# A change to a kernel

A Trainium2 kernel in raw Bass. Each change is traced through the code before it is run; then its result is given, and at the end why.

## The inputs

From the reference program:

~~~python
kernel_name = 'mk_adaln_d1_jaxref_r4_04c994'
~~~

The reference program's inputs, by name, type and shape:

~~~text
L0_attn_hidden_states: float32 [4, 512, 512]
L0_attn_Wq: float32 [512, 384]
L0_attn_Wk: float32 [512, 384]
L0_attn_Wv: float32 [512, 768]
L0_attn_Wa: float32 [512, 6]
L0_attn_Wb: float32 [512, 6]
L0_attn_Wg: float32 [512, 768]
L0_attn_Wo: float32 [768, 512]
L0_attn_conv_wq: float32 [384, 4]
L0_attn_conv_wk: float32 [384, 4]
L0_attn_conv_wv: float32 [768, 4]
L0_attn_A_log: float32 [6]
L0_attn_dt_bias: float32 [6]
L0_attn_norm_weight: float32 [128]
L0_ffn_w_gate: float32 [2048, 512]
L0_ffn_w_up: float32 [2048, 512]
L0_ffn_w_down: float32 [512, 2048]
L0_c: float32 [4, 512]
L0_wmod: float32 [512, 3072]
~~~

## The kernel

This version passes the check below. Parts that the changes do not touch are left out, as marked.

~~~python
import numpy as np
import concourse.bass as bass
from concourse import mybir
NB, SEQ, D, H, DK, DV, FF = 4, 512, 512, 6, 64, 128, 2048
NS = SEQ // 128
HEADS = [0, 2, 4, 1, 3, 5]
EPS = 1e-5
NT1 = 19
CONSTS = ["ident", "SG", "LE", "CH0", "CH1", "BO", "ON", "EP"]
def constants():
    i = np.arange(128)
    r, c = i[:, None], i[None, :]
    same = (r // 64) == (c // 64)
    m = {
        "ident": r == c,
        "SG": (r > c) & same,
        "LE": (r <= c) & same,
        "CH0": (r < 64) & (c >= 0),
        "CH1": (r >= 64) & (c >= 0),
        "BO": same,
        "ON": np.full((128, 128), 1.0 / 128),
        "EP": np.full((128, 128), EPS * DK),
# ... lines 23 to 31 left out
class Eng:
    def __init__(self, sem, serial=False):
        self.sem, self.n, self.q, self.seen, self.serial = sem, 0, [], {}, serial
    def wait(self, *toks):
        for t in toks:
            if t is None:
                continue
            if isinstance(t, (list, tuple)) and t and isinstance(t[0], (list, tuple)):
                self.wait(*t)
                continue
            if not t:
                continue
            sem, v = t
            if self.seen.get(id(sem), 0) < v:
                self.seen[id(sem)] = v
                self.q.append(lambda e, sem=sem, v=v: e.wait_ge(sem, v))
    def op(self, fn, *waits, inc=True):
        self.wait(*waits)
        if self.serial:
            self.wait((self.sem, self.n))
        if not inc:
            self.q.append(fn)
            return None
        self.n += 1
        self.q.append(lambda e: fn(e).then_inc(self.sem, 1))
        return (self.sem, self.n)
    def run(self, e):
        for f in self.q:
            f(e)
class Slot:
    def __init__(self, sem):
        self.sem, self.n = sem, 0
    def start(self, eng, out, in_, *waits):
        eng.wait(*waits)
        self.n += 16
        eng.q.append(lambda e: e.dma_start(out, in_).then_inc(self.sem, 16))
        return (self.sem, self.n)
class Ring:
    def __init__(self, n):
        self.n, self.i, self.free = n, -1, [[] for _ in range(n)]
    def take(self):
        self.i = (self.i + 1) % self.n
        return self.i, self.free[self.i]
def build(nc, x, W1, cw, dtb, alog, nw, Wo, cT, wmod, wg, cst, out):
    f32, f32r = mybir.dt.float32, mybir.dt.float32r
    ALU, ACT = mybir.AluOpType, mybir.ActivationFunctionType
    names = [0]
    def at(off, shape, dt=f32):
        names[0] += 1
        n = 4
        for s in shape[1:]:
            n *= s
        assert off % 32 == 0 and off + n <= 229216, (off, n)
        return nc.alloc_sbuf_tensor_at(f"t{names[0]}", shape, dt, offset=off)
    class Map:
        def __init__(self, base):
            self.p = base
        def new(self, shape, dt=f32):
            n = 4
            for s in shape[1:]:
                n *= s
            t = at(self.p, shape, dt)
            self.p += (n + 31) // 32 * 32
            return t
    scrU = nc.dram_tensor("scrU", (16, 128, 15, 128), f32).ap()
    scrA = nc.dram_tensor("scrA", (NS, 96, 32, 32), f32).ap()
    scrP = nc.dram_tensor("scrP", (NS, 96, 32, 32), f32).ap()
    scrX = nc.dram_tensor("scrX", (16, 128, D), f32).ap()
    M = Map(16384)
    NC_ = len(CONSTS) * 128
    cs = M.new([128, NC_ + 512 + 8])
    C = {n: cs[:, i * 128:(i + 1) * 128] for i, n in enumerate(CONSTS)}
    sel = cs[0:4, NC_:NC_ + 512]
    epsc, onec = cs[:, NC_ + 512:NC_ + 513], cs[:, NC_ + 513:NC_ + 514]
    ident = C["ident"]
    cwt = M.new([128, 12, 4])
    nwt = M.new([128, 1])
# ... lines 109 to 111 left out
    g, nbeta, beta, nbg = (M.new([128, 16, H]) for _ in range(4))
    EX = M.new([128, NS, 4, 24])
    GC = M.new([128, NS, 2, NB, 3])
    mv, rs = M.new([128, 16, 2]), M.new([128, 16])
    st6 = M.new([128, 2, 6])
    kT = M.new([128, 3, NB * SEQ])
    P = M.new([128, NS, 24, 128])
    top = M.p
    A_ = Map(top)
    Hhi, Hlo = A_.new([128, 4, NB * SEQ], f32r), A_.new([128, 4, NB * SEQ], f32r)
    a_after_h = A_.p
# ... lines 123 to 125 left out
    Y = [A_.new([128, SEQ]) for _ in range(2)]
    O = [A_.new([128, SEQ]) for _ in range(3)]
    Am = A_.new([128, NS, 24, 32])
    GMT = A_.new([128, H, 128])
    EV = A_.new([128, H, 128])
# ... lines 131 to 135 left out
    p_off = top - NS * 24 * 128 * 4
    S_ = Map(p_off)
    wm = [S_.new([128, 4, 512]) for _ in range(2)]
    modn = S_.new([4, 6, 512])
    X = [S_.new([128, D]) for _ in range(3)]
    XN = [S_.new([128, D]) for _ in range(2)]
    HF = [S_.new([128, 4, 128]) for _ in range(2)]
# ... lines 143 to 147 left out
    WH, WL = Whi + Wearly[0:2], Wlo + Wearly[2:4]
# ... lines 149 to 153 left out
    B_ = Map(top)
    S = B_.new([128, NB * 3, 128])
    Sg = B_.new([128, 3, 128])
    U = [B_.new([128, 15, 128]) for _ in range(2)]
    GMb, Eb = B_.new([128, H, 128]), B_.new([128, H, 128])
    Kbg, Kd, Qg = B_.new([128, 3, 2, 64]), [B_.new([128, 3, 2, 64]) for _ in range(2)], B_.new([128, 3, 2, 64])
    Vb = [B_.new([128, H, 128]) for _ in range(2)]
    QgT, WT = [B_.new([128, 3, 128]) for _ in range(2)], [B_.new([128, 3, 128]) for _ in range(2)]
    PAn, PAT = B_.new([128, H, 128]), [B_.new([128, H, 128]) for _ in range(2)]
    dl = B_.new([128, H, 128])
    O2, Q2, R, OZ = B_.new([128, H, 128]), B_.new([128, 3, 128]), B_.new([128, H, 128]), B_.new([128, H, 128])
    XB = [B_.new([128, D]) for _ in range(2)]
    YB = [B_.new([128, D]) for _ in range(2)]
    Wot = B_.new([128, H, D])
    gaB = B_.new([128, NB, D])
    assert B_.p <= 229216, B_.p
    c0 = Map(p_off - 3 * NB * SEQ * 4)
    yacc = c0.new([128, 16, D])
    gbB = c0.new([128, NB, D])
    XC = [c0.new([128, D]) for _ in range(2)]
    XNC = [c0.new([128, D]) for _ in range(2)]
    hfc_off = c0.p
    HFC = [c0.new([128, 4, 128]) for _ in range(2)]
    XC += [at(hfc_off + i * 2048, [128, D]) for i in range(2)]
    SI = [c0.new([128, 512]) for _ in range(2)]
    XF = [at(c0.p + i * 2048, [128, D]) for i in range(4)]
    FH = [c0.new([128, 512], f32r) for _ in range(4)]
    FL = [c0.new([128, 512], f32r) for _ in range(4)]
    assert c0.p <= top, (c0.p, top)
    GF = at(a_after_h, [128, 512])
    C_ = Map(229216 - 9 * 6144)
    assert a_after_h + 2048 <= C_.p
    Gb = [C_.new([128, 3, 512], f32r) for _ in range(5)]
    assert C_.p >= B_.p, (C_.p, B_.p)
    Graw = C_.new([128, 3, 512])
    Gb += [C_.new([128, 3, 512], f32r) for _ in range(3)]
    Ghi, Glo = [Gb[5], Gb[7], Gb[0], Gb[2]], [Gb[6], Gb[4], Gb[1], Gb[3]]
    PSt = nc.alloc_psum_tensor("ps", [128, 8, 512], f32)
    def bank(i):
        return PSt[:, i, :]
    def pair(i):
        return PSt[:, 2 * i:2 * i + 2, 0:384].rearrange("p a (m t) -> p a m t", m=3)
    def heads(t):
        return t.rearrange("p (a m) t -> p a m t", a=2)
    nsem = [0]
    def sem():
        nsem[0] += 1
        return nc.alloc_semaphore(f"s{nsem[0]}")
    PE, V, SC, SY = (Eng(sem()) for _ in range(4))
    G = Eng(sem(), serial=True)
    def slots(n):
        return [Slot(sem()) for _ in range(n)]
    def bc(ap, axis, shape):
        return ap.unsqueeze(axis).broadcast_to(shape)
    def mm(o, l, r, start, stop, last=False, *waits):
        return PE.op(lambda e: e.matmul(o, l, r, start=start, stop=stop, skip_group_check=True), *waits, inc=last)
    def mm3(o, lh, ll, rh, rl, first, stop, last=False):
        mm(o, lh, rh, first, False)
        mm(o, ll, rh, False, False)
        return mm(o, lh, rl, False, stop, last)
    def tr(o, i, idn, last=False, *waits):
        return PE.op(lambda e: e.transpose(o, i, idn), *waits, inc=last)
    def act(o, i, f, *waits, **k):
        return SC.op(lambda e: e.activation(o, i, f, **k), *waits)
    def tt(E, o, a, b, op, *waits):
        return E.op(lambda e: e.tensor_tensor(o, a, b, op), *waits)
    def ts(E, o, a, s1, s2, o1, o2, *waits):
        if s2 is None:
            return E.op(lambda e: e.tensor_scalar(o, a, s1, None, o1), *waits)
        return E.op(lambda e: e.tensor_scalar(o, a, s1, s2, o1, o2), *waits)
    def stt(o, a, s, b, o1, o2, *waits):
        return V.op(lambda e: e.scalar_tensor_tensor(o, a, s, b, o1, o2), *waits)
    def cp(E, o, i, *waits):
        return E.op(lambda e: e.tensor_copy(o, i), *waits)
    SC.q.append(lambda e: e.preload_act_table_set("silu_and_others"))
# ... lines 229 to 231 left out
    def load_x(u):
        s, b = u // 4, u % 4
        r, free = x_ring.take()
        return r, x_slots[r].start(SY, X[r][:, :], x[b, s * 128:(s + 1) * 128, :], free)
# ... lines 236 to 243 left out
    def load_mod(i):
        r, free = wm_ring.take()
        t_wm.append((r, wm_slots[r].start(SY, wm[r][:, :, :], wmod[:, :, i * 512:(i + 1) * 512], free)))
# ... lines 247 to 251 left out
    t_nw = k_nw.start(SY, nwt[:, :], nw)
# ... lines 253 to 255 left out
    WSEQ = [0, 1, 2, 3] + [4 + n for n in tiles]
# ... lines 257 to 259 left out
    def load_w(j):
        r, free = w_ring.take()
        return r, w_slots[r].start(SY, Wraw[r][:, :, :], W1[WSEQ[j]], free)
# ... lines 263 to 266 left out
    bfree = [[] for _ in range(8)]
    def split_w(j, ld):
        r, t = ld
        h, free = wh_ring.take()
        a = act(WH[h][:, :, :], Wraw[r][:, :, :], ACT.Copy, t, free)
        b = tt(V, WL[h][:, :, :], Wraw[r][:, :, :], WH[h][:, :, :].bitcast(f32), ALU.subtract, a, free)
        w_ring.free[r] = [b]
        return h, b
    def mod_rows(i):
        r, t = t_wm[i]
        bk = 6 + i % 2
        PE.wait(t, t_silu, bfree[bk])
        for k in range(4):
            tk = mm(bank(bk)[0:4, :], cTt[:, k, :], wm[r][:, k, :], k == 0, k == 3, k == 3)
        wm_ring.free[r] = [tk]
# ... lines 282 to 285 left out
        bfree[bk] = [tm]
        return tm
    def mod_cols(i, dst, tm):
        PE.wait(tm, t_id, bfree[6])
        for k in range(4):
            tk = tr(bank(6)[:, k * 4:k * 4 + 4], modn[:, i, k * 128:(k + 1) * 128], ident[0:4, 0:4], k == 3)
        t = cp(V, modT[:, dst, :, :].rearrange("p k b -> p (k b)"), bank(6)[:, 0:16], tk)
        bfree[6] = [t]
        return t
# ... lines 295 to 297 left out
    def rstd(u, src, t_src):
        n = u % 2
        a = V.op(lambda e: e.bn_stats(st6[:, n, :], src), t_src, st_free[n])
        a = V.op(lambda e: e.bn_aggr(mv[:, u, :], st6[:, n, :]), a)
        st_free[n] = [a]
        l = act(rs[:, u:u + 1], mv[:, u, 1:2], ACT.Ln, a, bias=epsc)
        return act(rs[:, u:u + 1], rs[:, u:u + 1], ACT.Exp, l, scale=-0.5)
    def norms(us, src, stats, XNs, HFs, i_sh, i_sc, t_mod, ring, base, res):
        N, st = len(us), {}
# ... lines 307 to 350 left out
    def src_x(n):
        r, t = xl[n]
        rd = []
        x_ring.free[r] = rd
        return X[r][:, :], t, rd
# ... lines 356 to 358 left out
    def norm_x():
        for n, _ in enumerate(norms(order, src_x, True, XN, HF, 0, 1, t_m, n_ring, 4, t_hn)):
            if 3 <= n + 2 < 16:
                xl.append(load_x(order[n + 2]))
            yield
# ... lines 364 to 368 left out
    for _ in range(6):
# ... lines 370 to 372 left out
    def late_mods(early):
        tms = early + [mod_rows(4), mod_rows(5)]
        t_sb, t_cb = mod_cols(3, 2, tms[1]), mod_cols(4, 3, tms[2])
        for n, i in ((0, 2), (1, 5)):
            src = modn[:, i, :]
            a = stt(gnat[:, n, :], src, -1.0, src, ALU.mult, ALU.max, tms[i - 2])
            a = ts(V, gnat[:, n, :], gnat[:, n, :], 0.25, None, ALU.max, None, a)
            c_ = ts(V, sgn[:, n, :], src, 0.0, 2.0, ALU.is_ge, ALU.mult, a)
            c_ = ts(V, sgn[:, n, :], sgn[:, n, :], -1.0, None, ALU.add, None, c_)
            t = tt(V, gnat[:, n, :], gnat[:, n, :], sgn[:, n, :], ALU.mult, c_)
        return t_sb, t_cb, t
    pr = Ring(4)
    def project(h, tw, b):
        i, free = pr.take()
        PE.wait(free, tw, t_hn[12 + b])
        c = slice(b * SEQ, (b + 1) * SEQ)
        for k in range(4):
            t = mm3(bank(i), WH[h][:, k, :], WL[h][:, k, :], Hhi[:, k, c], Hlo[:, k, c], k == 0, k == 3, k == 3)
        return i, t
    y_ring, o_ring = Ring(2), Ring(3)
    o_slots = slots(3)
    def conv(i, t, j, dst=None, between=lambda: None):
        y, free = y_ring.take() if dst is None else (None, [])
        p, yy = bank(i), Y[y] if dst is None else dst
        w = lambda n: cwt[:, j, n:n + 1]
        a = act(yy[:, :], p, ACT.Copy, t, free, t_cw, scale=w(3))
        for n in (2, 1, 0):
            d = 3 - n
            a = stt(yy[:, d:SEQ], p[:, 0:SEQ - d], w(n), yy[:, d:SEQ], ALU.mult, ALU.add, a)
            between()
        pr.free[i] = [a]
        return y, a
    t_scrU = {}
    def store_unit(o, t, tile, b):
        dst = scrU.rearrange("(s b) p j t -> b j p s t", b=4)[b, tile]
        src = O[o][:, :].rearrange("p (s t) -> p s t", s=4)
        tk = o_slots[o].start(SY, dst, src, t)
        o_ring.free[o] = [tk]
        t_scrU[(tile, b)] = tk
    def next_w(j):
        got_w = split_w(j, wl[j])
        if j + 2 < NT1:
            wl.append(load_w(j + 2))
        return got_w
# ... lines 417 to 433 left out
    wh_ring.free = [[t], [t]]
    SQ = [at(w_off, [128, 3, SEQ]), at(w_off + 6144, [128, 3, SEQ])]
# ... lines 436 to 443 left out
    bfree[7] = [t_z]
# ... lines 445 to 459 left out
    def k_square(b):
        kk = kT[:, :, b * SEQ:(b + 1) * SEQ]
        a = act(kk, kk, ACT.Silu, [t_k[(m, b)] for m in range(3)])
        t_sq[b] = tt(G, SQ[b % 2][:, :, :], kk, kk, ALU.mult, a, sq_free[b % 2])
# ... lines 464 to 487 left out
    pairs = Ring(2)
    pairs.free = [[bfree[4], bfree[5], n_ring.free], [bfree[6], bfree[7]]]
    def pfree(i, t):
        pairs.free[i] = [t]
# ... lines 492 to 496 left out
    t_ex, a_out, t_pz, din, t_P = {}, {}, {}, {}, {}
    gms = [GMT, EV, Ab[0], Ab[1]]
    gm_free, ev_free = [], []
    def decay_mult(u, GMx, free_gm):
        return tt(V, GMx[:, :, :], bc(C["SG"], 1, [128, H, 128]), bc(g[:, u, :], 2, [128, H, 128]), ALU.mult,
                  t_g, t_cst, free_gm)
    def decay_exp(a, GMx, Ex, free_e):
        p, free = pairs.take()
        PE.wait(a, free)
        for par in range(2):
            t = mm(PSt[:, 4 + 2 * p + par, 0:384], C["LE"], GMx[:, 3 * par:3 * par + 3, :], True, True, par == 1)
        e = act(heads(Ex), pair(2 + p), ACT.Exp, t, free_e)
        pfree(p, e)
        return t, e
    def sums(s):
        p, free = pairs.take()
# ... lines 513 to 520 left out
        for par in range(2):
# ... lines 522 to 526 left out
        t_ex[s] = w
    def inverse_1(s):
# ... lines 529 to 534 left out
        gm = [decay_mult(s * 4 + b, gms[b], gf[b]) for b in range(4)]
        yield
        SC.q.append(lambda e: e.preload_act_table_set("natural_log_exp_and_others"))
        E = []
# ... lines 539 to 542 left out
        ab_ring.free = [[t], [t]]
# ... lines 544 to 643 left out
    def begin(slot):
        for l, lane in enumerate(lanes):
            if running[l] is None and lane and lane[0][0] <= slot:
                running[l] = lane.pop(0)
            left[l] = running[l][1] if running[l] else 0
    def side(l, n=99):
        while running[l] and left[l] and n:
            left[l] -= 1
            n -= 1
            if next(running[l][2], "end") == "end":
                running[l] = None
                if lanes[l] and lanes[l][0][0] <= slot:
                    running[l] = lanes[l].pop(0)
                    left[l] += 1
# ... lines 658 to 685 left out
            side(l)
    t_sb, t_cb, t_gn = mods["sb"], mods["cb"], mods["gn"]
    SC.q.append(lambda e: e.preload_act_table_set("natural_log_exp_and_others"))
    p_ready = [t_P[(3, 3)], (V.sem, V.n), (PE.sem, PE.n), (SC.sem, SC.n), (G.sem, G.n)]
    stores = [t_scrU[k] for k in t_scrU]
    allA = p_ready + [o_ring.free]
    t_wo = slots(1)[0].start(SY, Wot[:, :, :], Wo, allA, stores)
    u_slots, u_ring = slots(2), Ring(2)
    xb_slots, xb_ring = slots(2), Ring(2)
    PE.wait(allA)
    V.wait(allA)
    SC.wait(allA)
    G.wait(allA)
    t_s0 = V.op(lambda e: e.memset(S[:, :, :], 0.0))
    t_d0 = V.op(lambda e: e.memset(dl[:, :, :], 0.0))
    def gate_rows(n, dst):
        for b in range(NB):
            p, free = pairs.take()
            bk = bank(4 + 2 * p)
            t = mm(bk, sel[:, b * 128:(b + 1) * 128], gnat[:, n, :], True, True, True, free, t_gn)
            a = act(dst[:, b, :], bk, ACT.Copy, t)
            pfree(p, a)
        return a
    t_ga = gate_rows(0, gaB)
    t_wo = act(Wot[:, :, :], Wot[:, :, :], ACT.Copy, t_wo, t_nw, scale=nwt[:, 0:1])
    gmb_free, eb_free, kbg_free, qg_free, pan_free = [], [], [], [], []
    r2 = {n: Ring(2) for n in ("Kd", "Vb", "QgT", "WT", "PAT")}
    dfree, ofree = [bfree[0], bfree[1], pr.free[0], pr.free[1]], [bfree[2], bfree[3], pr.free[2], pr.free[3]]
    t_S, S_read = {}, {}
    for b in range(4):
        t_S[b] = t_s0
    def load_u(u):
        r, free = u_ring.take()
        return r, u_slots[r].start(SY, U[r][:, :, :], scrU[u], allA, stores, free)
    ul = [load_u(0), load_u(1)]
    got = {}
    def prep(u):
        nonlocal gmb_free, eb_free, kbg_free, qg_free, pan_free
        s, b = u // 4, u % 4
        r, t_u = ul[u]
        col = slice(b * SEQ + s * 128, b * SEQ + s * 128 + 128)
        sc_ = lambda ap: bc(ap.rearrange("p (a m) -> p m a", a=2), 3, [128, 3, 2, 64])
        ex = lambda n: EX[:, s, n, b * 6:b * 6 + 6]
        q3 = lambda bk: bk[:, 0:384].rearrange("p (m a t) -> p m a t", m=3, a=2)
        o = {"r": r, "t_u": t_u}
        p, free = pairs.take()
        PE.wait(free, t_u)
        for m in range(3):
            tr(bank(4 + 2 * p)[:, m * 128:m * 128 + 128], kT[:, m, col], ident)
        for m in range(3):
            t = tr(bank(5 + 2 * p)[:, m * 128:m * 128 + 128], U[r][:, m, :], ident, m == 2)
        n_, free = r2["Kd"].take()
        o["Kd"] = n_
        o["t_kbg"] = tt(V, Kbg[:, :, :, :], q3(bank(4 + 2 * p)), sc_(nbg[:, u, :]), ALU.mult, t, kbg_free)
        o["t_kd"] = tt(V, Kd[n_][:, :, :, :], q3(bank(4 + 2 * p)), sc_(ex(1)), ALU.mult, free)
        t_qg = tt(V, Qg[:, :, :, :], q3(bank(5 + 2 * p)), sc_(ex(0)), ALU.mult, qg_free)
        pfree(p, t_qg)
        yield
        p, free = pairs.take()
        PE.wait(free)
        for h_ in range(6):
            t = tr(PSt[:, 4 + 2 * p + h_ // 3, (h_ % 3) * 128:(h_ % 3) * 128 + 128], U[r][:, 3 + h_, :], ident, h_ == 5)
        n_, free = r2["Vb"].take()
        o["Vb"] = n_
        o["t_vb"] = tt(V, heads(Vb[n_][:, :, :]), pair(2 + p),
                       bc(beta[:, u, :].rearrange("p (a m) -> p a m", a=2), 3, [128, 2, 3, 128]), ALU.mult, t, free)
        pfree(p, o["t_vb"])
        yield
        gm, e = decay_exp(decay_mult(u, GMb, gmb_free), GMb, Eb[:, :, :], eb_free)
        gmb_free = [gm]
        yield
        p, free = pairs.take()
        PE.wait(free, t_qg, o["t_kbg"], t_P[(s, b)])
        for m in range(3):
            t1 = tr(bank(4 + 2 * p)[:, m * 128:m * 128 + 128], Qg[:, m, :, :].rearrange("p a t -> p (a t)"), ident)
        for m in range(3):
            for par in range(2):
                t = mm(PSt[64 * par:64 * par + 64, 5 + 2 * p, m * 128:m * 128 + 128], Kbg[:, m, par, :],
                       P[:, s, b * 6 + par * 3 + m, :], True, True, m == 2 and par == 1)
        kbg_free, qg_free = [t], [t]
        n_, free = r2["QgT"].take()
        o["QgT"] = n_
        act(QgT[n_][:, :, :].rearrange("p m t -> p (m t)"), bank(4 + 2 * p)[:, 0:384], ACT.Copy, t, free)
        n_, free = r2["WT"].take()
        o["WT"] = n_
        o["t_wt"] = act(WT[n_][:, :, :].rearrange("p m t -> p (m t)"), bank(5 + 2 * p)[:, 0:384], ACT.Copy, free)
        pfree(p, o["t_wt"])
        yield
        p, free = pairs.take()
        PE.wait(free)
        for m in range(3):
            for par in range(2):
                q = slice(64 * par, 64 * par + 64)
                t = mm(PSt[:, 4 + 2 * p + par, m * 128:m * 128 + 128], U[r][q, m, :], kT[q, m, col], True, True,
                       m == 2 and par == 1)
        a = tt(V, heads(PAn[:, :, :]), pair(2 + p), heads(Eb[:, :, :]), ALU.mult, t, e, pan_free)
        pfree(p, a)
        eb_free = [a]
        p, free = pairs.take()
        PE.wait(free, a)
        for h_ in range(6):
            t = tr(PSt[:, 4 + 2 * p + h_ // 3, (h_ % 3) * 128:(h_ % 3) * 128 + 128], PAn[:, h_, :], ident, h_ == 5)
        pan_free = [t]
        n_, free = r2["PAT"].take()
        o["PAT"] = n_
        le = C["LE"].unsqueeze(1).unsqueeze(1).broadcast_to([128, 2, 3, 128])
        o["t_pat"] = tt(V, heads(PAT[n_][:, :, :]), pair(2 + p), le, ALU.mult, t, free)
        pfree(p, o["t_pat"])
        got[u] = o
        yield
    dl_w = [[t_d0], [t_d0]]
    dl_r = [[], []]
    sg_free = []
    def rec(u):
        nonlocal dfree, ofree, sg_free
        s, b = u // 4, u % 4
        o = got[u]
        kd, vb, qg, wt, pa = Kd[o["Kd"]], Vb[o["Vb"]], QgT[o["QgT"]], WT[o["WT"]], PAT[o["PAT"]]
        PE.wait(dfree, o["t_vb"], t_P[(s, b)], o["t_wt"])
        for m in range(3):
            for par in range(2):
                h_ = par * 3 + m
                mm(PSt[:, par, m * 128:m * 128 + 128], P[:, s, b * 6 + h_, :], vb[:, h_, :], m == 0, True)
        for c in range(2):
            q = slice(64 * c, 64 * c + 64)
            PE.wait(t_S[b])
            for m in range(3):
                for par in range(2):
                    w = slice(64 * par, 64 * par + 64)
                    t = mm(PSt[q, par, m * 128:m * 128 + 128], wt[w, m, q], S[w, b * 3 + m, :], False, True,
                           m == 2 and par == 1)
            t_dl = act(heads(dl[:, :, :])[q], pair(0)[q], ACT.Copy, t, dl_w[c], dl_r[0], dl_r[1])
            gcv = GC[:, s, c, b, :]
            t_sg = tt(G, Sg[:, :, :], S[:, b * 3:b * 3 + 3, :], bc(gcv, 2, [128, 3, 128]), ALU.mult, t_S[b], sg_free,
                      t_ex[s])
            if c == 0:
                PE.wait(ofree)
            for m in range(3):
                for par in range(2):
                    w = slice(64 * par, 64 * par + 64)
                    t_o1 = mm(PSt[:, 2 + par, m * 128 + 64 * c:m * 128 + 64 * c + 64], S[w, b * 3 + m, :],
                              qg[w, m, q], c == 0 and m == 0, True, m == 2 and par == 1)
            yield
            p, free = pairs.take()
            PE.wait(free, t_dl, o["t_kd"], o["t_pat"])
            for m in range(3):
                for par in range(2):
                    w = slice(64 * par, 64 * par + 64)
                    t_s = mm(PSt[w, 4 + 2 * p, m * 128:m * 128 + 128], kd[q, m, par, :], dl[q, par * 3 + m, :],
                             True, True, m == 2 and par == 1)
            a = tt(V, S[:, b * 3:b * 3 + 3, :], Sg[:, :, :],
                   bank(4 + 2 * p)[:, 0:384].rearrange("p (m t) -> p m t", m=3), ALU.add, t_s, t_sg, t_o1)
            t_S[b] = a
            sg_free = [a]
            pfree(p, a)
            for m in range(3):
                for par in range(2):
                    h_ = par * 3 + m
                    t_o = mm(PSt[:, 2 + par, m * 128 + 64 * c:m * 128 + 64 * c + 64], dl[:, h_, :], pa[:, h_, q],
                             False, True, m == 2 and par == 1)
            dl_r[c] = [t_o]
            yield
        dfree = [t_dl]
        o["t_o"] = t_o
        r2["Kd"].free[o["Kd"]] = [t_o]
        r2["Vb"].free[o["Vb"]] = [t_o]
        r2["QgT"].free[o["QgT"]] = [t_o]
        r2["WT"].free[o["WT"]] = [t_o]
        r2["PAT"].free[o["PAT"]] = [t_o]
    o2_free, q2_free, oz_free = [], [], []
    rr_free = []
    x1_slots, x1_ring = slots(2), Ring(2)
    xbl = {}
    def load_xb(u):
        s, b = u // 4, u % 4
        r, free = xb_ring.take()
        xbl[u] = (r, xb_slots[r].start(SY, XB[r][:, :], x[b, s * 128:(s + 1) * 128, :], allA, free))
    load_xb(0)
    load_xb(1)
    t_x1 = {}
    ho = lambda t: t[:, :, :].rearrange("p (a m) t -> p a (m t)", a=2)
    def post(u):
        nonlocal ofree, o2_free, q2_free, oz_free, rr_free
        s, b = u // 4, u % 4
        o = got[u]
        r = o["r"]
        op = PSt[:, 2:4, 0:384]
        a = act(ho(O2), op, ACT.Square, o["t_o"], o2_free)
        q = tt(G, Q2[:, :, :], U[r][:, 0:3, :], U[r][:, 0:3, :], ALU.mult, o["t_u"], q2_free)
        p, free = pairs.take()
        PE.wait(free, a, q)
        for par in range(2):
            mm(PSt[:, 4 + 2 * p + par, 0:384], C["ON"], O2[:, 3 * par:3 * par + 3, :], True, False)
        for par in range(2):
            w = slice(64 * par, 64 * par + 64)
            t = mm(PSt[:, 4 + 2 * p + par, 0:384], C["EP"][w, :], Q2[w, :, :], False, True, par == 1)
        o2_free, q2_free = [t], [t]
        a = act(ho(R), PSt[:, 4 + 2 * p:6 + 2 * p, 0:384], ACT.Ln, t, rr_free)
        pfree(p, a)
        a = act(R[:, :, :], R[:, :, :], ACT.Exp, a, scale=-0.5)
        a = tt(V, ho(OZ), op, ho(R), ALU.mult, a, oz_free)
        ofree = [a]
        rr_free = [a]
        a = tt(G, OZ[:, :, :], OZ[:, :, :], U[r][:, 9:15, :], ALU.mult, a)
        u_ring.free[r] = [a, o["t_o"], t]
        if u + 2 < 16:
            ul.append(load_u(u + 2))
        yield
        p, free = pairs.take()
        PE.wait(free, a, t_wo)
        for h_ in range(6):
            t = mm(bank(4 + 2 * p), OZ[:, h_, :], Wot[:, h_, :], h_ == 0, h_ == 5, h_ == 5)
        oz_free = [t]
        xr, t_x = xbl[u]
        k, free = x1_ring.take()
        a = tt(V, YB[k][:, :], bank(4 + 2 * p), gaB[:, b, :], ALU.mult, t, t_ga, free)
        pfree(p, a)
        a = tt(G, YB[k][:, :], YB[k][:, :], XB[xr][:, :], ALU.add, a, t_x)
        xb_ring.free[xr] = [a]
        t_r = rstd(u, YB[k][:, :], [a])
        t_x1[u] = x1_slots[k].start(SY, scrX[u], YB[k][:, :], a)
        x1_ring.free[k] = [t_x1[u], t_r]
        if u + 2 < 16:
            load_xb(u + 2)
        yield
    graw_slot = slots(1)[0]
    graw_free = []
    gw = Ring(4)
    def split_ff(r, t):
        nonlocal graw_free
        a = act(Ghi[r][:, :, :], Graw[:, :, :], ACT.Copy, t, gw.free[r])
        b_ = tt(V, Glo[r][:, :, :], Graw[:, :, :], Ghi[r][:, :, :].bitcast(f32), ALU.subtract, a, gw.free[r])
        graw_free = [b_]
        return b_
    def load_ff(j):
        t = graw_slot.start(SY, Graw[:, :, :], wg[j], graw_free)
        r, free = gw.take()
        return r, split_ff(r, t)
    fw = {}
    def weave(*gens):
        gens = [g_ for g_ in gens if g_ is not None]
        while gens:
            for g_ in list(gens):
                if next(g_, "end") == "end":
                    gens.remove(g_)
    weave(prep(0))
    for u in range(16):
        weave(rec(u), prep(u + 1) if u < 15 else None)
        weave(post(u))
        if u == 0:
            t_graw = graw_slot.start(SY, Graw[:, :, :], wg[0], allA, stores)
        if u == 1:
            fw[0] = (gw.take()[0], split_ff(0, t_graw))
            fw[1] = (gw.take()[0], graw_slot.start(SY, Graw[:, :, :], wg[1], graw_free))
    allB = [(E_.sem, E_.n) for E_ in (PE, V, SC, G)] + [x1_ring.free, xb_ring.free, u_ring.free]
    for E_ in (PE, V, SC, G, SY):
        E_.wait(allB)
    SC.q.append(lambda e: e.preload_act_table_set("silu_and_others"))
    hf_free[:] = [[], []]
    xn_free[:] = [[], []]
    pairs.free = [[], []]
    xf_slots, xc_slots, xc_ring = slots(4), slots(4), Ring(4)
    def load_xc(u, *w):
        r, free = xc_ring.take()
        return r, xc_slots[r].start(SY, XC[r][:, :], scrX[u], t_x1[u], free, *w)
# ... lines 951 to 954 left out
    def src_c(n):
        rd = []
        if n < 4:
            f_first.append(rd)
            return XF[n][:, :], xf[n], rd
        r, t = xl[n]
        xc_ring.free[r] = rd
        return XC[r][:, :], t, rd
    def norm_c():
        xc_ring.n = 2
        for n, _ in enumerate(norms(order, src_c, False, XNC, HFC, 2, 3, [t_sb, t_cb], Ring(1), 7, t_hc)):
            if 4 <= n + 1 < 16:
                xl[n + 1] = load_xc(order[n + 1])
            yield
    nrm = norm_c()
    for _ in range(8):
        next(nrm)
    t_gb = gate_rows(1, gbB)
# ... lines 973 to 975 left out
    yb.free = [[pairs.free[0]], [], [pairs.free[1]]]
    si_ring, f_ring = Ring(2), Ring(4)
    f_ring.free = [list(r_) for r_ in f_first]
    gf_free = []
    t_y = {}
    outs = []
    xo = {}
    NG = 8
# ... lines 984 to 1011 left out
    def down(q, b, fs, step):
        for s in range(4):
# ... lines 1014 to 1018 left out
                t = mm3(bank(4 + i), FH[k][:, tk], FL[k][:, tk], Ghi[w][:, 2, :], Glo[w][:, 2, :], n == 0, n == 1,
                        n == 1)
            if q == 0:
                t_y[u] = cp(V, yacc[:, u, :], bank(4 + i), t)
            else:
                t_y[u] = tt(V, yacc[:, u, :], bank(4 + i), yacc[:, u, :], ALU.add, t, t_y[u])
            yb.free[i] = [t_y[u]]
            if q == NG - 1:
                r, t_x = xo[u]
                a = tt(G, yacc[:, u, :], yacc[:, u, :], gbB[:, b, :], ALU.mult, t_y[u], t_gb)
                a = tt(G, yacc[:, u, :], yacc[:, u, :], XC[r][:, :], ALU.add, a, t_x)
                xc_ring.free[r] = [a]
                outs.append(Slot(sem()).start(SY, out[b, s * 128:(s + 1) * 128, :], yacc[:, u, :], a))
            step()
        for k, w, _ in fs:
            f_ring.free[k] = [t]
# ... lines 1035 to 1059 left out
    down(*pend, lambda: None)
    SY.wait(outs)
    with nc.Block() as block:
        @block.sync
        def _(e):
            SY.run(e)
        @block.tensor
        def _(e):
            PE.run(e)
        @block.vector
        def _(e):
            V.run(e)
        @block.scalar
        def _(e):
            SC.run(e)
        @block.gpsimd
        def _(e):
            G.run(e)
def tiles(w, n):
    return np.ascontiguousarray(w.reshape(4, 128, n, 128).transpose(2, 1, 0, 3))
def kernel(**inputs):
# ... lines 1081 to 1083 left out
    A = lambda n: v["L0_attn_" + n]
# ... lines 1085 to 1110 left out
    h = {k: nc.dram_tensor("in_" + k, a.shape, mybir.dt.from_np(a.dtype), kind="ExternalInput").ap()
         for k, a in arrays.items()}
    out = nc.dram_tensor("out", (NB, SEQ, D), mybir.dt.float32, kind="ExternalOutput").ap()
# ... lines 1114 to 1118 left out
~~~

## The check

Each version is built for the chip and then run in the instruction-level simulator with its race detector on. The run must end, and the outputs must be finite and agree with the reference within bounds. A version can fail by a data race, a semaphore race, a deadlock, NaN or inf, wrong values, a read of memory that it has not written, or a refusal by the build. The simulator fills memory that was never written with NaN and refuses most reads of bytes that still belong to an earlier tile.

## Change 1, to the kernel above

~~~diff
--- before.py
+++ after.py
@@ -154,40 +154,50 @@
     B_ = Map(top)
     S = B_.new([128, NB * 3, 128])
     Sg = B_.new([128, 3, 128])
-    U = [B_.new([128, 15, 128]) for _ in range(2)]
+    U = [B_.new([128, 9, 128]) for _ in range(2)]
+    UG = [B_.new([128, H, 128]) for _ in range(2)]
     GMb, Eb = B_.new([128, H, 128]), B_.new([128, H, 128])
     Kbg, Kd, Qg = B_.new([128, 3, 2, 64]), [B_.new([128, 3, 2, 64]) for _ in range(2)], B_.new([128, 3, 2, 64])
     Vb = [B_.new([128, H, 128]) for _ in range(2)]
     QgT, WT = [B_.new([128, 3, 128]) for _ in range(2)], [B_.new([128, 3, 128]) for _ in range(2)]
     PAn, PAT = B_.new([128, H, 128]), [B_.new([128, H, 128]) for _ in range(2)]
     dl = B_.new([128, H, 128])
-    O2, Q2, R, OZ = B_.new([128, H, 128]), B_.new([128, 3, 128]), B_.new([128, H, 128]), B_.new([128, H, 128])
+    O2, R, OT, OZ = (B_.new([128, H, 128]) for _ in range(4))
+    OZh, OZl = B_.new([128, H, 128], f32r), B_.new([128, H, 128], f32r)
+    Q2 = [B_.new([128, 3, 128]) for _ in range(3)]
     XB = [B_.new([128, D]) for _ in range(2)]
     YB = [B_.new([128, D]) for _ in range(2)]
+    Woh = B_.new([128, H, D], f32r)
+    wol_off = B_.p
     Wot = B_.new([128, H, D])
+    Wol = at(wol_off, [128, H, D], f32r)
     gaB = B_.new([128, NB, D])
     assert B_.p <= 229216, B_.p
     c0 = Map(p_off - 3 * NB * SEQ * 4)
-    yacc = c0.new([128, 16, D])
+    SI = [c0.new([128, 512]) for _ in range(2)]
     gbB = c0.new([128, NB, D])
     XC = [c0.new([128, D]) for _ in range(2)]
+    yacc2 = c0.new([128, 4, D])
+    assert c0.p <= p_off
+    c0 = Map(p_off)
+    Graw = c0.new([128, 3, 512])
+    Gb = [c0.new([128, 3, 512], f32r) for _ in range(3)]
+    yacc = at(c0.p, [128, 12, D])
+    assert c0.p + 12 * 2048 <= top
+    c0 = Map(a_after_h)
     XNC = [c0.new([128, D]) for _ in range(2)]
     hfc_off = c0.p
     HFC = [c0.new([128, 4, 128]) for _ in range(2)]
     XC += [at(hfc_off + i * 2048, [128, D]) for i in range(2)]
-    SI = [c0.new([128, 512]) for _ in range(2)]
     XF = [at(c0.p + i * 2048, [128, D]) for i in range(4)]
     FH = [c0.new([128, 512], f32r) for _ in range(4)]
     FL = [c0.new([128, 512], f32r) for _ in range(4)]
-    assert c0.p <= top, (c0.p, top)
-    GF = at(a_after_h, [128, 512])
-    C_ = Map(229216 - 9 * 6144)
-    assert a_after_h + 2048 <= C_.p
-    Gb = [C_.new([128, 3, 512], f32r) for _ in range(5)]
-    assert C_.p >= B_.p, (C_.p, B_.p)
-    Graw = C_.new([128, 3, 512])
-    Gb += [C_.new([128, 3, 512], f32r) for _ in range(3)]
-    Ghi, Glo = [Gb[5], Gb[7], Gb[0], Gb[2]], [Gb[6], Gb[4], Gb[1], Gb[3]]
+    GF = c0.new([128, 512])
+    Gb += [c0.new([128, 3, 512], f32r) for _ in range(5)]
+    assert c0.p <= 229216, c0.p
+    Ghi, Glo = [Gb[0], Gb[2], Gb[4], Gb[6]], [Gb[1], Gb[3], Gb[5], Gb[7]]
+    def ya(u):
+        return yacc[:, u, :] if u < 12 else yacc2[:, u - 12, :]
     PSt = nc.alloc_psum_tensor("ps", [128, 8, 512], f32)
     def bank(i):
         return PSt[:, i, :]
@@ -686,18 +696,32 @@
             side(l)
     t_sb, t_cb, t_gn = mods["sb"], mods["cb"], mods["gn"]
     SC.q.append(lambda e: e.preload_act_table_set("natural_log_exp_and_others"))
-    p_ready = [t_P[(3, 3)], (V.sem, V.n), (PE.sem, PE.n), (SC.sem, SC.n), (G.sem, G.n)]
+    allA = [(E_.sem, E_.n) for E_ in (PE, V, SC, G)] + [o_ring.free]
     stores = [t_scrU[k] for k in t_scrU]
-    allA = p_ready + [o_ring.free]
-    t_wo = slots(1)[0].start(SY, Wot[:, :, :], Wo, allA, stores)
-    u_slots, u_ring = slots(2), Ring(2)
+    u_slots, u_ring, g_slots, g_ring = slots(2), Ring(2), slots(2), Ring(2)
     xb_slots, xb_ring = slots(2), Ring(2)
-    PE.wait(allA)
-    V.wait(allA)
-    SC.wait(allA)
-    G.wait(allA)
-    t_s0 = V.op(lambda e: e.memset(S[:, :, :], 0.0))
-    t_d0 = V.op(lambda e: e.memset(dl[:, :, :], 0.0))
+    ul, gl, xbl, got = {}, {}, {}, {}
+    def load_u(u):
+        r, free = u_ring.take()
+        ul[u] = (r, u_slots[r].start(SY, U[r][:, :, :], scrU[u, :, 0:9], allA, stores, free))
+    def load_g(u):
+        r, free = g_ring.take()
+        gl[u] = (r, g_slots[r].start(SY, UG[r][:, :, :], scrU[u, :, 9:15], allA, stores, free))
+    def load_xb(u):
+        s, b = u // 4, u % 4
+        r, free = xb_ring.take()
+        xbl[u] = (r, xb_slots[r].start(SY, XB[r][:, :], x[b, s * 128:(s + 1) * 128, :], allA, free))
+    load_u(0)
+    load_g(0)
+    load_u(1)
+    t_wo = slots(1)[0].start(SY, Wot[:, :, :], Wo, allA)
+    load_g(1)
+    load_xb(0)
+    load_xb(1)
+    for E_ in (PE, V, SC, G):
+        E_.wait(allA)
+    t_s0 = G.op(lambda e: e.memset(S[:, :, :], 0.0))
+    t_d0 = G.op(lambda e: e.memset(dl[:, :, :], 0.0))
     def gate_rows(n, dst):
         for b in range(NB):
             p, free = pairs.take()
@@ -706,28 +730,27 @@
             a = act(dst[:, b, :], bk, ACT.Copy, t)
             pfree(p, a)
         return a
-    t_ga = gate_rows(0, gaB)
-    t_wo = act(Wot[:, :, :], Wot[:, :, :], ACT.Copy, t_wo, t_nw, scale=nwt[:, 0:1])
-    gmb_free, eb_free, kbg_free, qg_free, pan_free = [], [], [], [], []
+    def setup_b():
+        o["t_ga"] = gate_rows(0, gaB)
+        yield
+        a = act(Wot[:, :, :], Wot[:, :, :], ACT.Copy, t_wo, t_nw, scale=nwt[:, 0:1])
+        a = act(Woh[:, :, :], Wot[:, :, :], ACT.Copy, a)
+        o["t_wo"] = tt(G, Wol[:, :, :], Wot[:, :, :], Woh[:, :, :].bitcast(f32), ALU.subtract, a)
+        yield
+    o = {}
+    st = {k: [] for k in ("gmb", "eb", "kbg", "qg", "pan", "sg", "d", "o", "o2", "r", "ot", "oz", "ozs")}
     r2 = {n: Ring(2) for n in ("Kd", "Vb", "QgT", "WT", "PAT")}
-    dfree, ofree = [bfree[0], bfree[1], pr.free[0], pr.free[1]], [bfree[2], bfree[3], pr.free[2], pr.free[3]]
-    t_S, S_read = {}, {}
-    for b in range(4):
-        t_S[b] = t_s0
-    def load_u(u):
-        r, free = u_ring.take()
-        return r, u_slots[r].start(SY, U[r][:, :, :], scrU[u], allA, stores, free)
-    ul = [load_u(0), load_u(1)]
-    got = {}
+    r2["Q2"] = Ring(3)
+    t_S = {b: t_s0 for b in range(NB)}
     def prep(u):
-        nonlocal gmb_free, eb_free, kbg_free, qg_free, pan_free
         s, b = u // 4, u % 4
         r, t_u = ul[u]
         col = slice(b * SEQ + s * 128, b * SEQ + s * 128 + 128)
         sc_ = lambda ap: bc(ap.rearrange("p (a m) -> p m a", a=2), 3, [128, 3, 2, 64])
         ex = lambda n: EX[:, s, n, b * 6:b * 6 + 6]
         q3 = lambda bk: bk[:, 0:384].rearrange("p (m a t) -> p m a t", m=3, a=2)
-        o = {"r": r, "t_u": t_u}
+        o = {}
+        gm = decay_mult(u, GMb, st["gmb"])
         p, free = pairs.take()
         PE.wait(free, t_u)
         for m in range(3):
@@ -736,10 +759,16 @@
             t = tr(bank(5 + 2 * p)[:, m * 128:m * 128 + 128], U[r][:, m, :], ident, m == 2)
         n_, free = r2["Kd"].take()
         o["Kd"] = n_
-        o["t_kbg"] = tt(V, Kbg[:, :, :, :], q3(bank(4 + 2 * p)), sc_(nbg[:, u, :]), ALU.mult, t, kbg_free)
+        t_kbg = tt(V, Kbg[:, :, :, :], q3(bank(4 + 2 * p)), sc_(nbg[:, u, :]), ALU.mult, t, t_ex[s], st["kbg"])
         o["t_kd"] = tt(V, Kd[n_][:, :, :, :], q3(bank(4 + 2 * p)), sc_(ex(1)), ALU.mult, free)
-        t_qg = tt(V, Qg[:, :, :, :], q3(bank(5 + 2 * p)), sc_(ex(0)), ALU.mult, qg_free)
+        t_qg = tt(V, Qg[:, :, :, :], q3(bank(5 + 2 * p)), sc_(ex(0)), ALU.mult, st["qg"])
         pfree(p, t_qg)
+        n_, free = r2["Q2"].take()
+        o["Q2"] = n_
+        o["t_q2"] = tt(G, Q2[n_][:, :, :], U[r][:, 0:3, :], U[r][:, 0:3, :], ALU.mult, t_u, free)
+        yield
+        gm, e = decay_exp(gm, GMb, Eb[:, :, :], st["eb"])
+        st["gmb"] = [gm]
         yield
         p, free = pairs.take()
         PE.wait(free)
@@ -751,18 +780,29 @@
                        bc(beta[:, u, :].rearrange("p (a m) -> p a m", a=2), 3, [128, 2, 3, 128]), ALU.mult, t, free)
         pfree(p, o["t_vb"])
         yield
-        gm, e = decay_exp(decay_mult(u, GMb, gmb_free), GMb, Eb[:, :, :], eb_free)
-        gmb_free = [gm]
-        yield
         p, free = pairs.take()
-        PE.wait(free, t_qg, o["t_kbg"], t_P[(s, b)])
+        PE.wait(free)
         for m in range(3):
-            t1 = tr(bank(4 + 2 * p)[:, m * 128:m * 128 + 128], Qg[:, m, :, :].rearrange("p a t -> p (a t)"), ident)
+            for par in range(2):
+                q = slice(64 * par, 64 * par + 64)
+                t = mm(PSt[:, 4 + 2 * p + par, m * 128:m * 128 + 128], U[r][q, m, :], kT[q, m, col], True, True,
+                       m == 2 and par == 1)
+        u_ring.free[r] = [t, o["t_q2"]]
+        if u + 2 < 16:
+            load_u(u + 2)
+        a_s = tt(V, heads(PAn[:, :, :]), pair(2 + p), heads(Eb[:, :, :]), ALU.mult, t, e, st["pan"])
+        pfree(p, a_s)
+        st["eb"] = [a_s]
+        yield
+        p, free = pairs.take()
+        PE.wait(free, t_qg, t_kbg, t_P[(s, b)])
+        for m in range(3):
+            tr(bank(4 + 2 * p)[:, m * 128:m * 128 + 128], Qg[:, m, :, :].rearrange("p a t -> p (a t)"), ident)
         for m in range(3):
             for par in range(2):
                 t = mm(PSt[64 * par:64 * par + 64, 5 + 2 * p, m * 128:m * 128 + 128], Kbg[:, m, par, :],
                        P[:, s, b * 6 + par * 3 + m, :], True, True, m == 2 and par == 1)
-        kbg_free, qg_free = [t], [t]
+        st["kbg"], st["qg"] = [t], [t]
         n_, free = r2["QgT"].take()
         o["QgT"] = n_
         act(QgT[n_][:, :, :].rearrange("p m t -> p (m t)"), bank(4 + 2 * p)[:, 0:384], ACT.Copy, t, free)
@@ -772,20 +812,10 @@
         pfree(p, o["t_wt"])
         yield
         p, free = pairs.take()
-        PE.wait(free)
-        for m in range(3):
-            for par in range(2):
-                q = slice(64 * par, 64 * par + 64)
-                t = mm(PSt[:, 4 + 2 * p + par, m * 128:m * 128 + 128], U[r][q, m, :], kT[q, m, col], True, True,
-                       m == 2 and par == 1)
-        a = tt(V, heads(PAn[:, :, :]), pair(2 + p), heads(Eb[:, :, :]), ALU.mult, t, e, pan_free)
-        pfree(p, a)
-        eb_free = [a]
-        p, free = pairs.take()
-        PE.wait(free, a)
+        PE.wait(free, a_s)
         for h_ in range(6):
             t = tr(PSt[:, 4 + 2 * p + h_ // 3, (h_ % 3) * 128:(h_ % 3) * 128 + 128], PAn[:, h_, :], ident, h_ == 5)
-        pan_free = [t]
+        st["pan"] = [t]
         n_, free = r2["PAT"].take()
         o["PAT"] = n_
         le = C["LE"].unsqueeze(1).unsqueeze(1).broadcast_to([128, 2, 3, 128])
@@ -795,17 +825,17 @@
         yield
     dl_w = [[t_d0], [t_d0]]
     dl_r = [[], []]
-    sg_free = []
+    ho = lambda t: t[:, :, :].rearrange("p (a m) t -> p a (m t)", a=2)
     def rec(u):
-        nonlocal dfree, ofree, sg_free
         s, b = u // 4, u % 4
         o = got[u]
         kd, vb, qg, wt, pa = Kd[o["Kd"]], Vb[o["Vb"]], QgT[o["QgT"]], WT[o["WT"]], PAT[o["PAT"]]
-        PE.wait(dfree, o["t_vb"], t_P[(s, b)], o["t_wt"])
+        PE.wait(st["d"], o["t_vb"], t_P[(s, b)])
         for m in range(3):
             for par in range(2):
                 h_ = par * 3 + m
                 mm(PSt[:, par, m * 128:m * 128 + 128], P[:, s, b * 6 + h_, :], vb[:, h_, :], m == 0, True)
+        PE.wait(o["t_wt"])
         for c in range(2):
             q = slice(64 * c, 64 * c + 64)
             PE.wait(t_S[b])
@@ -816,10 +846,10 @@
                            m == 2 and par == 1)
             t_dl = act(heads(dl[:, :, :])[q], pair(0)[q], ACT.Copy, t, dl_w[c], dl_r[0], dl_r[1])
             gcv = GC[:, s, c, b, :]
-            t_sg = tt(G, Sg[:, :, :], S[:, b * 3:b * 3 + 3, :], bc(gcv, 2, [128, 3, 128]), ALU.mult, t_S[b], sg_free,
+            t_sg = tt(G, Sg[:, :, :], S[:, b * 3:b * 3 + 3, :], bc(gcv, 2, [128, 3, 128]), ALU.mult, t_S[b], st["sg"],
                       t_ex[s])
             if c == 0:
-                PE.wait(ofree)
+                PE.wait(st["o"])
             for m in range(3):
                 for par in range(2):
                     w = slice(64 * par, 64 * par + 64)
@@ -836,7 +866,7 @@
             a = tt(V, S[:, b * 3:b * 3 + 3, :], Sg[:, :, :],
                    bank(4 + 2 * p)[:, 0:384].rearrange("p (m t) -> p m t", m=3), ALU.add, t_s, t_sg, t_o1)
             t_S[b] = a
-            sg_free = [a]
+            st["sg"] = [a]
             pfree(p, a)
             for m in range(3):
                 for par in range(2):
@@ -844,64 +874,59 @@
                     t_o = mm(PSt[:, 2 + par, m * 128 + 64 * c:m * 128 + 64 * c + 64], dl[:, h_, :], pa[:, h_, q],
                              False, True, m == 2 and par == 1)
             dl_r[c] = [t_o]
-            yield
-        dfree = [t_dl]
-        o["t_o"] = t_o
-        r2["Kd"].free[o["Kd"]] = [t_o]
-        r2["Vb"].free[o["Vb"]] = [t_o]
-        r2["QgT"].free[o["QgT"]] = [t_o]
-        r2["WT"].free[o["WT"]] = [t_o]
-        r2["PAT"].free[o["PAT"]] = [t_o]
-    o2_free, q2_free, oz_free = [], [], []
-    rr_free = []
+            if c == 0:
+                yield
+        st["d"] = [t_dl]
+        for n in ("Kd", "Vb", "QgT", "WT", "PAT"):
+            r2[n].free[o[n]] = [t_o]
+        a = act(ho(OT), PSt[:, 2:4, 0:384], ACT.Copy, t_o, st["ot"])
+        st["o"] = [a]
+        o["t_o2"] = tt(G, O2[:, :, :], OT[:, :, :], OT[:, :, :], ALU.mult, a, st["o2"])
+        gr, t_g_ = gl[u]
+        o["t_og"] = tt(G, OT[:, :, :], OT[:, :, :], UG[gr][:, :, :], ALU.mult, o["t_o2"], t_g_)
+        g_ring.free[gr] = [o["t_og"]]
+        if u + 2 < 16:
+            load_g(u + 2)
+        yield
     x1_slots, x1_ring = slots(2), Ring(2)
-    xbl = {}
-    def load_xb(u):
+    t_x1 = {}
+    def post(u):
         s, b = u // 4, u % 4
-        r, free = xb_ring.take()
-        xbl[u] = (r, xb_slots[r].start(SY, XB[r][:, :], x[b, s * 128:(s + 1) * 128, :], allA, free))
-    load_xb(0)
-    load_xb(1)
-    t_x1 = {}
-    ho = lambda t: t[:, :, :].rearrange("p (a m) t -> p a (m t)", a=2)
-    def post(u):
-        nonlocal ofree, o2_free, q2_free, oz_free, rr_free
-        s, b = u // 4, u % 4
-        o = got[u]
-        r = o["r"]
-        op = PSt[:, 2:4, 0:384]
-        a = act(ho(O2), op, ACT.Square, o["t_o"], o2_free)
-        q = tt(G, Q2[:, :, :], U[r][:, 0:3, :], U[r][:, 0:3, :], ALU.mult, o["t_u"], q2_free)
+        r = got[u]
         p, free = pairs.take()
-        PE.wait(free, a, q)
+        PE.wait(free, r["t_o2"], r["t_q2"])
         for par in range(2):
             mm(PSt[:, 4 + 2 * p + par, 0:384], C["ON"], O2[:, 3 * par:3 * par + 3, :], True, False)
         for par in range(2):
             w = slice(64 * par, 64 * par + 64)
-            t = mm(PSt[:, 4 + 2 * p + par, 0:384], C["EP"][w, :], Q2[w, :, :], False, True, par == 1)
-        o2_free, q2_free = [t], [t]
-        a = act(ho(R), PSt[:, 4 + 2 * p:6 + 2 * p, 0:384], ACT.Ln, t, rr_free)
+            t = mm(PSt[:, 4 + 2 * p + par, 0:384], C["EP"][w, :], Q2[r["Q2"]][w, :, :], False, True, par == 1)
+        st["o2"] = [t]
+        r2["Q2"].free[r["Q2"]] = [t]
+        a = act(ho(R), PSt[:, 4 + 2 * p:6 + 2 * p, 0:384], ACT.Ln, t, st["r"])
         pfree(p, a)
         a = act(R[:, :, :], R[:, :, :], ACT.Exp, a, scale=-0.5)
-        a = tt(V, ho(OZ), op, ho(R), ALU.mult, a, oz_free)
-        ofree = [a]
-        rr_free = [a]
-        a = tt(G, OZ[:, :, :], OZ[:, :, :], U[r][:, 9:15, :], ALU.mult, a)
-        u_ring.free[r] = [a, o["t_o"], t]
-        if u + 2 < 16:
-            ul.append(load_u(u + 2))
+        yield
+        a = tt(V, OZ[:, :, :], OT[:, :, :], R[:, :, :], ALU.mult, a, r["t_og"], st["oz"])
+        st["ot"] = [a]
+        st["r"] = [a]
+        hi = act(OZh[:, :, :], OZ[:, :, :], ACT.Copy, a, st["ozs"])
+        yield
+        lo = tt(V, OZl[:, :, :], OZ[:, :, :], OZh[:, :, :].bitcast(f32), ALU.subtract, hi, st["ozs"])
+        st["oz"] = [lo]
         yield
         p, free = pairs.take()
-        PE.wait(free, a, t_wo)
+        PE.wait(free, lo, o["t_wo"])
         for h_ in range(6):
-            t = mm(bank(4 + 2 * p), OZ[:, h_, :], Wot[:, h_, :], h_ == 0, h_ == 5, h_ == 5)
-        oz_free = [t]
+            t = mm3(bank(4 + 2 * p), OZh[:, h_, :], OZl[:, h_, :], Woh[:, h_, :], Wol[:, h_, :], h_ == 0, h_ == 5,
+                    h_ == 5)
+        st["ozs"] = [t]
         xr, t_x = xbl[u]
         k, free = x1_ring.take()
-        a = tt(V, YB[k][:, :], bank(4 + 2 * p), gaB[:, b, :], ALU.mult, t, t_ga, free)
+        a = tt(V, YB[k][:, :], bank(4 + 2 * p), gaB[:, b, :], ALU.mult, t, o["t_ga"], free)
         pfree(p, a)
         a = tt(G, YB[k][:, :], YB[k][:, :], XB[xr][:, :], ALU.add, a, t_x)
         xb_ring.free[xr] = [a]
+        yield
         t_r = rstd(u, YB[k][:, :], [a])
         t_x1[u] = x1_slots[k].start(SY, scrX[u], YB[k][:, :], a)
         x1_ring.free[k] = [t_x1[u], t_r]
@@ -928,13 +953,13 @@
             for g_ in list(gens):
                 if next(g_, "end") == "end":
                     gens.remove(g_)
-    weave(prep(0))
-    for u in range(16):
-        weave(rec(u), prep(u + 1) if u < 15 else None)
-        weave(post(u))
-        if u == 0:
-            t_graw = graw_slot.start(SY, Graw[:, :, :], wg[0], allA, stores)
-        if u == 1:
+    weave(prep(0), setup_b())
+    for u in range(17):
+        weave(rec(u) if u < 16 else None, prep(u + 1) if u < 15 else None, post(u - 1) if u else None)
+        if u == 8:
+            p_read = (PE.sem, PE.n)
+            t_graw = graw_slot.start(SY, Graw[:, :, :], wg[0], p_read)
+        if u == 10:
             fw[0] = (gw.take()[0], split_ff(0, t_graw))
             fw[1] = (gw.take()[0], graw_slot.start(SY, Graw[:, :, :], wg[1], graw_free))
     allB = [(E_.sem, E_.n) for E_ in (PE, V, SC, G)] + [x1_ring.free, xb_ring.free, u_ring.free]
@@ -1019,16 +1044,16 @@
                 t = mm3(bank(4 + i), FH[k][:, tk], FL[k][:, tk], Ghi[w][:, 2, :], Glo[w][:, 2, :], n == 0, n == 1,
                         n == 1)
             if q == 0:
-                t_y[u] = cp(V, yacc[:, u, :], bank(4 + i), t)
+                t_y[u] = cp(V, ya(u), bank(4 + i), t)
             else:
-                t_y[u] = tt(V, yacc[:, u, :], bank(4 + i), yacc[:, u, :], ALU.add, t, t_y[u])
+                t_y[u] = tt(V, ya(u), bank(4 + i), ya(u), ALU.add, t, t_y[u])
             yb.free[i] = [t_y[u]]
             if q == NG - 1:
                 r, t_x = xo[u]
-                a = tt(G, yacc[:, u, :], yacc[:, u, :], gbB[:, b, :], ALU.mult, t_y[u], t_gb)
-                a = tt(G, yacc[:, u, :], yacc[:, u, :], XC[r][:, :], ALU.add, a, t_x)
+                a = tt(G, ya(u), ya(u), gbB[:, b, :], ALU.mult, t_y[u], t_gb)
+                a = tt(G, ya(u), ya(u), XC[r][:, :], ALU.add, a, t_x)
                 xc_ring.free[r] = [a]
-                outs.append(Slot(sem()).start(SY, out[b, s * 128:(s + 1) * 128, :], yacc[:, u, :], a))
+                outs.append(Slot(sem()).start(SY, out[b, s * 128:(s + 1) * 128, :], ya(u), a))
             step()
         for k, w, _ in fs:
             f_ring.free[k] = [t]
~~~

### Trace

1. Hunks in order.
 - Allocation, B_: U becomes 2×[128,9,128], UG 2×[128,6,128]; OT, OZh, OZl, Woh and three Q2 are new; Wol lies on Wot's bytes.
 - Allocation, c0: SI, gbB, XC, yacc2 on kT; Graw, Gb[0..2], yacc on P; XNC, HFC, XF, FH, FL, GF, Gb[3..7] at a_after_h.
 - Phase start: allA loses t_P[(3,3)]; new load_g and g_ring; memsets move to G; setup_b makes gaB, Woh, Wol.
 - prep: decay_mult first, Q2 on G, scores before W, earlier U release.
 - rec: later t_wt wait, OT copied from banks 2 and 3, O2 and gate on G.
 - post: five slices, f32r split, mm3.
 - Main loop: 17 trips, post one unit behind; Graw load at u==8, split at u==10.
 - down: ya(u).

2. Space in B_. The old B_ holds 99328 bytes. U plus UG is 9216+6144 = 15360, the old U size. O2, R, OT, OZ, OZh, OZl, Q2 take 12288+6144+4608 = 23040 against 10752, so +12288; Woh adds 12288. The new end is top+123904, which needs top <= 105312. The exact top is unprinted (lines 109 to 111), but the old `assert C_.p >= B_.p` compared 229216-55296+30720 = 204640 with top+99328, giving the same 105312. The new assert holds.

3. Space in c0. On kT: 4096+8192+4096+8192 = 24576, exactly p_off. On P: 6144+18432 = 24576, then yacc 24576, total 49152, exactly top. At a_after_h = top+65536: 4096+4096+8192+8192+2048+30720 = 57344, ending at top+122880. All fit. XF still lies on FH, and XC[2:4] still on HFC, as the old map had them.

4. Does the early Graw load overwrite live P? Graw and Gb[0..2] cover the first 24576 bytes of P; one s is 24*128*4 = 12288, so s = 0 and 1, units 0..7. After trip 8 the code emits rec(8) and prep(9), both s = 2. `p_read = (PE.sem, PE.n)` follows every P read of units 0..7, and the Trainium skill's TensorE page says matmuls complete in program order. SY waits for p_read; ACT's Ghi[0]=Gb[0] write waits for t_graw, and V's Glo[0]=Gb[1] waits for that ACT op. Closed. Gb[3], which lies in B's space, is Glo[1]; `fw[1]` only loads Graw here. Its split is in left-out lines after the allB waits.

5. Is losing t_P[(3,3)] from allA safe? merge is left out, so the token's kind is not visible. An engine token is covered by the four engine counts. In either case prep and rec keep `PE.wait(..., t_P[(s, b)])` before reading P. Stage A's stores out of O remain covered by `o_ring.free`. No printed line gives a race. bfree and pr.free, removed from the first dfree and ofree, guard banks 0..3 against stage A; PE's wait on all engine counts replaces them.

6. U release. prep(0) reads U[0] rows 0:3 and 3:9 by transposes and scores, and rows 0:3 by G for Q2. `u_ring.free[r] = [t, o["t_q2"]]` follows the scores, so load_u(2) to slot 0 waits for both. Rows 9:15 now live in UG, loaded as `scrU[u, :, 9:15]`; its reader waits for t_g_, and `g_ring.free` is t_og before load_g(u+2). A middle trip u=7 loads U for unit 10 from prep(8) and UG for unit 9 from rec(7); the last loads stop at `u + 2 < 16`. Each slot has its own semaphore with one DMA in flight.

7. Q2 ring of 3. Trip u runs prep(u+1), which takes slot (u+1)%3, last held by u-2. post(u-2) ran in trip u-1 and set that free entry. Kd, Vb, QgT, WT, PAT with two slots: unit u-1's rec freed them in trip u-1. Each take finds its real token.

8. prep's moves. GMb is written after st["gmb"], the last PE read; decay_exp waits for it. Eb waits st["eb"]; PAn waits st["pan"], and its transposes wait a_s. Kd and Qg skip the wait for PE's t, but Kbg, earlier on V, carries it. QgT has no token in rec; its ACT op precedes WT's on ACT's FIFO queue, and t_wt is waited for before either is read.

9. OT and banks 2, 3. rec(u) slice 4 copies OT from PSUM after t_o, waiting st["ot"]. That entry is set by post(u-1) slice 2, emitted in round 2, so it is the current one and not one unit stale. O2 waits st["o2"], set in post(u-1) slice 1. G writes O2 from OT, then gates OT in place; V's OZ waits t_og. st["o"] = the ACT copy, and the next unit's first write there waits for it in `if c == 0`. Bank conflict on 2 and 3: none.

10. Do pairs leak across slices? Every `pairs.take()` in prep, rec, post, gate_rows reaches its pfree before the next yield or next take, so interleaving hands out no bank with an outdated token. Banks 0 and 1 go through st["d"] = t_dl.

11. Wol on Wot. Wot is scaled by ACT after the DMA, Woh copied after that, then G reads Wot and Woh and writes Wol at the same element positions and width. Only mm3 reads afterwards, behind `o["t_wo"]`. G touches only SBUF here, in 4-byte elements. For the f32r output from G, the Trainium skill does not say it is barred, and the page on GPSIMD lists TENSOR_TENSOR as its instruction. OZh and OZl follow the WH/WL scheme on ACT and V; their rewrite waits st["ozs"], the PE read.

12. Names: prep and rec bind a local o, post binds none, so `o["t_ga"]` and `o["t_wo"]` are the outer dict, filled during the first weave. In trip 16 only post(15) runs. post writes YB after x1_ring's store token; its free entry is set before the next post takes.

13. Deadlock: every token waited for belongs to an operation already emitted, and each queue keeps emission order, so no cycle forms; the SY wait at u==8 needs only earlier work.

14. Values: o*gate*R equals the old (o*R)*gate; O2 is taken before the gate; `mm3` keeps hi and lo terms. S and dl are zeroed by G before reads through t_s0 and t_d0.

15. Phase C: all engines and SY wait allB, which includes the scrX stores. UG loads are consumed by G and so are inside its count. yacc and yacc2 are written at q == 0 before any add, by 12+4 units.

16. Weighed: no fault followed. The riskiest access is the Graw and Gb[0..1] write over P in mid-recurrence, closed by `p_read = (PE.sem, PE.n)` after trip 8. Residual doubt lies in merge, left out, and in G's f32r output. The forecast is a pass.

Verdict before the run: it passes the check (chance of passing: 86 in 100).

### Result

The version passed the check.

## Why change 1 passed

A near version failed with a data race:

~~~text
RaceCondition: Single-core race (core 0)
READ(t91_139) without proper synchronization with prior op WRITE(t91_139) which is Pool instruction #164, but this READ is only synchronized with Pool instructions through #161.
Prior Instruction I-11247 :  PL TensorTensor wait:S[s5]>=158 out=[dt.float32@t91_139_set:[[384, 128], [1, 384]]] in=[dt.float32@t65_113_set:[[1152, 128], [1, 384]], dt.float32@t65_113_set:[[1152, 128], [1, 384]]] op=AluOpType.mult  update:S[s5]++1
[cut]
~~~

From that version to this one:

~~~diff
--- before.py
+++ after.py
@@ -165,5 +165,5 @@
     O2, R, OT, OZ = (B_.new([128, H, 128]) for _ in range(4))
     OZh, OZl = B_.new([128, H, 128], f32r), B_.new([128, H, 128], f32r)
-    Q2 = [B_.new([128, 3, 128]) for _ in range(2)]
+    Q2 = [B_.new([128, 3, 128]) for _ in range(3)]
     XB = [B_.new([128, D]) for _ in range(2)]
     YB = [B_.new([128, D]) for _ in range(2)]
@@ -740,5 +740,6 @@
     o = {}
     st = {k: [] for k in ("gmb", "eb", "kbg", "qg", "pan", "sg", "d", "o", "o2", "r", "ot", "oz", "ozs")}
-    r2 = {n: Ring(2) for n in ("Kd", "Vb", "QgT", "WT", "PAT", "Q2")}
+    r2 = {n: Ring(2) for n in ("Kd", "Vb", "QgT", "WT", "PAT")}
+    r2["Q2"] = Ring(3)
     t_S = {b: t_s0 for b in range(NB)}
     def prep(u):
~~~

The place that could most easily have broken is the Q2 buffer. Trip u emits `rec(u)`, `prep(u + 1)` and `post(u - 1)` in turn, so Pool's write of Q2 for unit u+1 is emitted before the matmuls in `post` that read Q2 for unit u-1.

With `r2["Q2"] = Ring(3)` and three tiles, unit u+1 takes the slot of unit u-2, whose `r2["Q2"].free[r["Q2"]] = [t]` was set in trip u-1.

With two slots, unit u+1 shares a slot with unit u-1. Its free list does not yet hold that unit's read, and the read waits only for older Pool work. The message fits: output rows of 384 elements are Q2, the two equal inputs with rows of 1152 are U. In trip 1, `t_o2` of unit 0 is followed on Pool by `t_og`, `t_sg` of unit 1 and then Q2 of unit 2, three later, as #161 and #164 are. That unit and the reading matmul are likely; the message as printed names neither. The rule, from the code and the message: a slot's free token must be recorded before the slot is taken again.

On a chip. No chip run of this version is shown, and a pass in the simulator leaves that open.

The trace in hindsight. Step 7 decided it: "takes slot (u+1)%3, last held by u-2" closes exactly the race that the two-slot version met. Step 16 ranked another access, Graw over P, as riskiest; the near version broke at Q2.

Step 4 is false where it says "After trip 8 the code emits rec(8) and prep(9)": both are emitted inside trip 8, before `p_read` is taken; afterwards come rec(9) and prep(10). Its conclusion stands, since units from 8 on have s of 2 or more.

The byte sums in steps 2 and 3 recount correctly. Step 5 touched the left-out merge. The pass settles, for the builder and simulator only, the f32r output on Pool in step 11.

To carry over. When a software pipeline is deepened so that a producer for a later unit is emitted before an earlier unit's reader, count the units live at the moment of each ring take, and check that the slot's last reader has already recorded its free token.
